# Exponent matmuls of the four batches merged into one, with a new layout for their row operands and three constants moved into a shared buffer

A Trainium2 kernel in raw Bass, reviewed for correctness before it was run.

## The reference

~~~python
import numpy as np
import jax
import jax.numpy as jnp
def _softmax(x, axis=-1):
    return jax.nn.softmax(x, axis=axis)
def _gelu(x):
    return jax.nn.gelu(x, approximate=True)
def _silu(x):
    return jax.nn.silu(x)
def _sigmoid(x):
    return jax.nn.sigmoid(x)
def _layernorm(x, axis=-1, eps=1e-05):
    m = jnp.mean(x, axis=axis, keepdims=True)
    v = jnp.var(x, axis=axis, keepdims=True)
    return (x - m) / jnp.sqrt(v + eps)
def _scatter_add(tgt, idx, src, axis=0):
    return tgt.at[idx].add(src)
def _segment_sum(src, seg, n):
    return jax.ops.segment_sum(src, seg, n)
kernel_name = 'mk_seq_preln_d1_jaxref_r8_11cc29'
def setup_inputs(seed: int=0):
    np.random.seed(seed)
    _w = jnp.asarray
    def _L0_attn_setup():
        import jax, jax.numpy as jnp
        import numpy as np
        B, S, HID = (2, 256, 512)
        H, P, N, G, K = (128, 64, 128, 8, 4)
        INTER = H * P
        CONV_DIM = INTER + 2 * G * N
        CHUNK = 128
        EPS = 1e-05
        DT_MIN, DT_MAX = (0.0, 100.0)
        def _segsum(a):
            c = a.shape[-1]
            s = jnp.cumsum(a, axis=-1)
            diff = s[..., :, None] - s[..., None, :]
            mask = jnp.tril(jnp.ones((c, c), dtype=bool))
            return jnp.where(mask, diff, -jnp.inf)
        key = jax.random.key(seed)
        ks = jax.random.split(key, 4)
        proj = INTER + CONV_DIM + H
        return {'x': jax.random.normal(ks[0], (B, S, HID), jnp.float32), 'in_proj_w': jax.random.normal(ks[1], (proj, HID), jnp.float32) * 0.02, 'conv_w': jax.random.normal(ks[2], (CONV_DIM, 1, K), jnp.float32) * 0.2, 'conv_b': jnp.zeros((CONV_DIM,), jnp.float32), 'dt_bias': jnp.ones((H,), jnp.float32), 'A_log': jnp.log(jnp.arange(1, H + 1, dtype=jnp.float32)), 'D': jnp.ones((H,), jnp.float32), 'norm_w': jnp.ones((INTER,), jnp.float32), 'out_proj_w': jax.random.normal(ks[3], (HID, INTER), jnp.float32) * 0.02}
    _L0_attn_in = _L0_attn_setup()
    def _L0_ffn_setup():
        import jax, jax.numpy as jnp
        import numpy as np
        BS = 128
        FP8_MAX = 448.0
        def act_quant(x):
            T, K = x.shape
            xb = x.reshape(T, K // BS, BS)
            amax = jnp.max(jnp.abs(xb), axis=-1)
            scale = amax / FP8_MAX + 1e-12
            xq = (xb / scale[:, :, None]).reshape(T, K)
            return (xq, scale)
        def linear_dsv3(x, wq, w_scale):
            T, K = x.shape
            N = wq.shape[0]
            xq, xs = act_quant(x)
            xdq = (xq.reshape(T, K // BS, BS) * xs[:, :, None]).reshape(T, K)
            wdq = (wq.reshape(N // BS, BS, K // BS, BS) * w_scale[:, None, :, None]).reshape(N, K)
            return xdq @ wdq.T
        key = jax.random.key(seed)
        ks = jax.random.split(key, 4)
        DIM, INTER = (512, 1792)
        def make_qweight(k, n, m):
            w = jax.random.normal(k, (n, m), dtype=jnp.float32) * 0.02
            wb = w.reshape(n // BS, BS, m // BS, BS)
            amax = jnp.max(jnp.abs(wb), axis=(1, 3))
            scale = amax / FP8_MAX + 1e-12
            wq = (wb / scale[:, None, :, None]).reshape(n, m)
            return (wq, scale)
        x = jax.random.normal(ks[0], (2, 128, DIM), dtype=jnp.float32)
        w1, w1_scale = make_qweight(ks[1], INTER, DIM)
        w3, w3_scale = make_qweight(ks[2], INTER, DIM)
        w2, w2_scale = make_qweight(ks[3], DIM, INTER)
        return {'x': x, 'w1': w1, 'w1_scale': w1_scale, 'w3': w3, 'w3_scale': w3_scale, 'w2': w2, 'w2_scale': w2_scale}
    _L0_ffn_in = _L0_ffn_setup()
    _d = {'L0_attn_x': _L0_attn_in['x'], 'L0_attn_in_proj_w': _L0_attn_in['in_proj_w'], 'L0_attn_conv_w': _L0_attn_in['conv_w'], 'L0_attn_conv_b': _L0_attn_in['conv_b'], 'L0_attn_dt_bias': _L0_attn_in['dt_bias'], 'L0_attn_A_log': _L0_attn_in['A_log'], 'L0_attn_D': _L0_attn_in['D'], 'L0_attn_norm_w': _L0_attn_in['norm_w'], 'L0_attn_out_proj_w': _L0_attn_in['out_proj_w'], 'L0_ffn_w1': _L0_ffn_in['w1'], 'L0_ffn_w1_scale': _L0_ffn_in['w1_scale'], 'L0_ffn_w3': _L0_ffn_in['w3'], 'L0_ffn_w3_scale': _L0_ffn_in['w3_scale'], 'L0_ffn_w2': _L0_ffn_in['w2'], 'L0_ffn_w2_scale': _L0_ffn_in['w2_scale']}
    _x0 = _d['L0_attn_x']
    _d['L0_attn_x'] = jax.random.normal(jax.random.fold_in(jax.random.key(seed), 1), (4, 256, 512), dtype=_x0.dtype)
    del _x0
    return _d
def reference(L0_attn_x, L0_attn_in_proj_w, L0_attn_conv_w, L0_attn_conv_b, L0_attn_dt_bias, L0_attn_A_log, L0_attn_D, L0_attn_norm_w, L0_attn_out_proj_w, L0_ffn_w1, L0_ffn_w1_scale, L0_ffn_w3, L0_ffn_w3_scale, L0_ffn_w2, L0_ffn_w2_scale):
    def _L0_attn_ref(x, in_proj_w, conv_w, conv_b, dt_bias, A_log, D, norm_w, out_proj_w):
        import jax, jax.numpy as jnp
        import numpy as np
        B, S, HID = (2, 256, 512)
        H, P, N, G, K = (128, 64, 128, 8, 4)
        INTER = H * P
        CONV_DIM = INTER + 2 * G * N
        CHUNK = 128
        EPS = 1e-05
        DT_MIN, DT_MAX = (0.0, 100.0)
        def _segsum(a):
            c = a.shape[-1]
            s = jnp.cumsum(a, axis=-1)
            diff = s[..., :, None] - s[..., None, :]
            mask = jnp.tril(jnp.ones((c, c), dtype=bool))
            return jnp.where(mask, diff, -jnp.inf)
        b, s, _ = x.shape
        proj = jnp.einsum('bsd,ed->bse', x, in_proj_w)
        gate = proj[..., :INTER]
        hBC = proj[..., INTER:INTER + CONV_DIM]
        dt = proj[..., INTER + CONV_DIM:]
        xc = jnp.transpose(hBC, (0, 2, 1))
        xc = jax.lax.conv_general_dilated(xc, conv_w, (1,), [(K - 1, 0)], dimension_numbers=('NCH', 'OIH', 'NCH'), feature_group_count=CONV_DIM)
        xc = xc + conv_b[None, :, None]
        hBC = jax.nn.silu(jnp.transpose(xc, (0, 2, 1)))
        hs = hBC[..., :INTER].reshape(b, s, H, P)
        Bm = hBC[..., INTER:INTER + G * N].reshape(b, s, G, N)
        Cm = hBC[..., INTER + G * N:].reshape(b, s, G, N)
        A = -jnp.exp(A_log)
        dt = jnp.clip(jax.nn.softplus(dt + dt_bias), DT_MIN, DT_MAX)
        rep = H // G
        Bh = jnp.repeat(Bm, rep, axis=2)
        Ch = jnp.repeat(Cm, rep, axis=2)
        nc = s // CHUNK
        xch = (hs * dt[..., None]).reshape(b, nc, CHUNK, H, P)
        Bc = Bh.reshape(b, nc, CHUNK, H, N)
        Cc = Ch.reshape(b, nc, CHUNK, H, N)
        A_dt = (dt * A).reshape(b, nc, CHUNK, H).transpose(0, 3, 1, 2)
        A_cum = jnp.cumsum(A_dt, axis=-1)
        L = jnp.exp(_segsum(A_dt))
        Y_diag = jnp.einsum('bzlhn,bzshn,bhzls,bzshp->bzlhp', Cc, Bc, L, xch)
        decay_states = jnp.exp(A_cum[..., -1:] - A_cum)
        states = jnp.einsum('bzlhn,bhzl,bzlhp->bzhpn', Bc, decay_states, xch)
        states_p = jnp.concatenate([jnp.zeros_like(states[:, :1]), states], axis=1)
        A_last = jnp.pad(A_cum[..., -1], ((0, 0), (0, 0), (1, 0)))
        decay_chunk = jnp.exp(_segsum(A_last))
        new_states = jnp.einsum('bhzc,bchpn->bzhpn', decay_chunk, states_p)
        prev = new_states[:, :-1]
        Y_off = jnp.einsum('bzlhn,bzhpn,bhzl->bzlhp', Cc, prev, jnp.exp(A_cum))
        Y = (Y_diag + Y_off).reshape(b, s, H, P) + hs * D[None, None, :, None]
        y = Y.reshape(b, s, INTER)
        g = y * jax.nn.silu(gate)
        gg = g.reshape(b, s, G, INTER // G)
        var = jnp.mean(gg * gg, axis=-1, keepdims=True)
        gg = gg * jax.lax.rsqrt(var + EPS)
        out = gg.reshape(b, s, INTER) * norm_w
        return jnp.einsum('bsi,oi->bso', out, out_proj_w)
    def _L0_ffn_ref(x, w1, w1_scale, w3, w3_scale, w2, w2_scale):
        import jax, jax.numpy as jnp
        import numpy as np
        BS = 128
        FP8_MAX = 448.0
        def act_quant(x):
            T, K = x.shape
            xb = x.reshape(T, K // BS, BS)
            amax = jnp.max(jnp.abs(xb), axis=-1)
            scale = amax / FP8_MAX + 1e-12
            xq = (xb / scale[:, :, None]).reshape(T, K)
            return (xq, scale)
        def linear_dsv3(x, wq, w_scale):
            T, K = x.shape
            N = wq.shape[0]
            xq, xs = act_quant(x)
            xdq = (xq.reshape(T, K // BS, BS) * xs[:, :, None]).reshape(T, K)
            wdq = (wq.reshape(N // BS, BS, K // BS, BS) * w_scale[:, None, :, None]).reshape(N, K)
            return xdq @ wdq.T
        B, S, D = x.shape
        xf = x.reshape(-1, D)
        g = linear_dsv3(xf, w1, w1_scale)
        u = linear_dsv3(xf, w3, w3_scale)
        h = jax.nn.silu(g) * u
        y = linear_dsv3(h, w2, w2_scale)
        return y.reshape(B, S, D)
    x = L0_attn_x
    x = x + _L0_attn_ref(_layernorm(x, axis=-1), L0_attn_in_proj_w, L0_attn_conv_w, L0_attn_conv_b, L0_attn_dt_bias, L0_attn_A_log, L0_attn_D, L0_attn_norm_w, L0_attn_out_proj_w)
    x = x + _L0_ffn_ref(_layernorm(x, axis=-1), L0_ffn_w1, L0_ffn_w1_scale, L0_ffn_w3, L0_ffn_w3_scale, L0_ffn_w2, L0_ffn_w2_scale)
    return x
_drawn_inputs = setup_inputs
def setup_inputs(seed=0):
    import zlib
    import numpy as np
    out = dict(_drawn_inputs(seed))
    spreads = {'L0_attn_conv_b': (0.0, 0.1),
     'L0_attn_dt_bias': (1.0, 0.6),
     'L0_attn_D': (1.0, 0.2),
     'L0_attn_norm_w': (1.0, 0.2)}
    factors = {'L0_attn_A_log': 8.0,
     'L0_ffn_w1_scale': 8.0,
     'L0_ffn_w3_scale': 8.0,
     'L0_ffn_w2_scale': 8.0}
    for name, (base, spread) in spreads.items():
        noise = np.random.default_rng([zlib.crc32(name.encode()), seed]).standard_normal(out[name].shape)
        drawn = base * np.exp(spread * noise) if base else spread * noise
        out[name] = jnp.asarray(drawn.astype(out[name].dtype))
    for name, factor in factors.items():
        out[name] = (out[name] * factor).astype(out[name].dtype)
    return out
~~~

## The kernel before

This version passed the check below.

Parts that the change does not touch are left out, as marked.

~~~python
from contextlib import ExitStack
import concourse.bass as bass
from concourse import mybir
F32 = mybir.dt.float32
F32R = mybir.dt.float32r
BF16 = mybir.dt.bfloat16
ALU = mybir.AluOpType
ACT = mybir.ActivationFunctionType
AX = mybir.AxisListType.X
P = 128
B, S, HID = 4, 256, 512
H, HD, N, G, K = 128, 64, 128, 8, 4
INTER = H * HD
TOK = B * S
HALF = TOK // 2
TT = TOK // P
KD = HID // P
TILES = INTER // P
TPG = TILES // G
PAR = K + 3
FF = 1792
FC = 256
NFC = FF // FC
QB = 128
FP8_MAX = 448.0
EPS = 1e-5
UNITS = 6
SLOT = [0, 1, 2, 3, 0, 1]
class Tally:
    def __init__(self, sem, start, step, window=0):
        self.sem, self.start, self.step, self.win = sem, start, step, window
    def at(self, g, j, n):
        return g * (TPG * self.step + self.win) + j * self.step + (self.start + n)
    def window(self, g, n):
        return g * (TPG * self.step + self.win) + (TPG * self.step + self.start + n)
def over_tiles(eng, step, window):
    with eng.Fori(0, G - 1) as g:
        with eng.Fori(0, TPG // 2) as p:
            step(g, 2 * p, 0, True, True)
            step(g, 2 * p + 1, 1, True, True)
        window(g, True)
    with eng.Fori(0, TPG // 2 - 1) as p:
        step(G - 1, 2 * p, 0, True, True)
        step(G - 1, 2 * p + 1, 1, True, True)
    step(G - 1, TPG - 2, 0, True, False)
    step(G - 1, TPG - 1, 1, False, False)
    window(G - 1, False)
def over_chunks(eng, chunk):
    with eng.Fori(0, NFC // 2) as p:
        chunk(2 * p, 0, True)
        chunk(2 * p + 1, 1, True)
    chunk(NFC - 1, 0, False)
def mamba_ffn(nc, x, win, wdt, par, parbc, dt_bias, a_log, wout, w1, w3, w2, s1, s3, s2, out):
    rows_r = nc.dram_tensor("rows_r", (3, H, TOK), BF16, kind="Internal").ap()
    rows_l = nc.dram_tensor("rows_l", (3, H, 3 * HALF), BF16, kind="Internal").ap()
    with ExitStack() as ctx:
        def sb(name, shape, dt=F32):
            return ctx.enter_context(nc.sbuf_tensor(name, shape, dt))
        def sem(name):
            return ctx.enter_context(nc.semaphore(name))
        xhi = sb("xhi", [P, KD, TOK], F32R)
        xlo = sb("xlo", [P, KD, TOK], F32R)
        gated = sb("gated", [P, TPG, TOK])
        resid = sb("resid", [P, TT, HID])
        wo_hi = sb("wo_hi", [P, TPG, HID], F32R)
        wo_lo = sb("wo_lo", [P, TPG, HID], F32R)
        wo_raw = sb("wo_raw", [P, HID])
        w_raw = sb("w_raw", [P, 2, HID])
        w_hi = sb("w_hi", [P, 2, 2, HID], F32R)
        w_lo = sb("w_lo", [P, 2, 2, HID], F32R)
        g_hi = sb("g_hi", [P, 2, 4, P], F32R)
        g_lo = sb("g_lo", [P, 2, 4, P], F32R)
        v = sb("v", [P, 2, HALF])
        hs = sb("hs", [P, 2, TOK])
        gate = sb("gate", [P, 2, TOK])
        xdt = sb("xdt", [P, TT, P])
        M = sb("M", [P, 4, HALF])
        bc = M[:, :, :].rearrange("p (a u) f -> p a (u f)", a=2)
        cb = sb("cb", [P, 3, HALF])
        row_r = sb("row_r", [64, 2, TOK], BF16)
        row_l = sb("row_l", [64, 2, 3 * HALF], BF16)
        sq = sb("sq", [P, 2, HALF])
        sqacc = sb("sqacc", [P, TOK])
        dt = sb("dt", [P, TT, H])
        ident = sb("ident", [P, P])
        upto = sb("upto", [P, P])
        after = sb("after", [P, P])
        ones = sb("ones", [P, 1])
        par_sb = sb("par_sb", [P, TILES, PAR])
        parbc_sb = sb("parbc_sb", [P, G, 2, K + 1])
        bias_bc = sb("bias_bc", [P, H])
        nega_bc = sb("nega_bc", [P, H])
        stats = sb("stats", [P, 2, 6])
        mv = sb("mv", [P, TT, 2])
        rstd = sb("rstd", [P, TT])
        minus_half = sb("minus_half", [P, TT])
        rg = sb("rg", [P, TT])
        qs = sb("qs", [P, 2, 4])
        qr = sb("qr", [P, 2, 4])
        flat = gated[:, :, :].rearrange("p a f -> p (a f)")
        xn = flat[:, 0:2 * HID].rearrange("p (a f) -> p a f", a=2)
        pre = [flat[:, i * TOK:(i + 1) * TOK] for i in range(TPG)]
        dtv, dte, dtu, dtl, dtq, dta = pre[1:7]
        wdt_raw = pre[7][:, 0:HID]
        dt_heads = xdt[:, :, :].rearrange("p t f -> p (t f)")
        acum, rem = dtv, dtu
        rev, revrem = dte[:, 0:HALF], dte[:, HALF:TOK]
        r_part = flat[:, 4 * TOK:6 * TOK].bitcast(BF16)[:, 0:3 * TOK].rearrange("p (k f) -> p k f", k=3)
        neg_part = flat[:, 6 * TOK:8 * TOK].bitcast(BF16)[:, 0:3 * TOK].rearrange("p (k f) -> p k f", k=3)
        rev_part = pre[0].bitcast(BF16)[:, 0:3 * HALF].rearrange("p (k f) -> p k f", k=3)
        f_raw = [M[:, 0:2, :].rearrange("p a f -> p (a f)"), M[:, 2:4, :].rearrange("p a f -> p (a f)"),
                 cb[:, 0:2, :].rearrange("p a f -> p (a f)")]
        fh = flat[:, 3 * TOK:4 * TOK].rearrange("p (a f) -> p a f", a=4)
        s1_sb, s3_sb, s2_sb = [xdt[:, i, 0:NFC * 8].rearrange("p (c n k) -> p c n k", c=NFC, n=2) for i in range(3)]
        six = [wo_hi[:, 2 * i:2 * i + 2, :].rearrange("p a f -> p (a f)") for i in range(4)] + \
# ... lines 116 to 122 left out
        def bank(name):
            return ctx.enter_context(nc.psum_tensor(name, [P, HALF], F32))
        proj = [bank("proj0"), bank("proj1")]
        diff = [bank("diff0"), bank("diff1")]
        ybank = [bank("y0"), bank("y1")]
        trb = bank("trb")
        misc = bank("misc")
        xbank = proj + diff
        bc_banks = ((diff, proj), (proj, diff))
        s_x = [sem(f"x{t}_loaded") for t in range(TT)]
        s_par = sem("params_loaded")
        s_wdt = sem("wdt_loaded")
        s_ffs = sem("ffn_scales_loaded")
        s_const = sem("consts_made")
        s_wdt_split = sem("wdt_split")
        n1 = {k: sem(f"norm1_{k}") for k in ("var", "rstd", "x", "turned", "upper", "lower")}
# ... lines 139 to 209 left out
        f_acc = sem("ffn_y_added")
        block = ctx.enter_context(nc.Block())
        def halves(t, h):
            return t[:, h * HALF:(h + 1) * HALF]
        def per_batch(ap):
            return ap.rearrange("p (b s) -> p b s", b=2)
        @block.sync
        def _(sp):
            for t in range(TT):
                sp.dma_start(resid[:, t, :], x[t * P:(t + 1) * P, :]).then_inc(s_x[t], 16)
                if t == 1:
                    sp.dma_start(wdt_raw, wdt).then_inc(s_wdt, 16)
                    sp.dma_start(bias_bc[:, :], dt_bias.partition_broadcast(P)).then_inc(s_par, 16)
                    sp.dma_start(nega_bc[:, :], a_log.partition_broadcast(P)).then_inc(s_par, 16)
            sp.dma_start(par_sb[:, :, :], par).then_inc(s_par, 16)
            sp.dma_start(parbc_sb[:, :, :, :], parbc).then_inc(s_par, 16)
            def load_pair(n, before):
                for i in range(2):
                    if before is not None:
                        sp.wait_ge(split.sem, before + (i - 1))
                    sp.dma_start(w_raw[:, i, :], win[n, i, :, :]).then_inc(s_raw[i], 16)
            for n in range(3):
                load_pair(n, 2 * n if n else None)
            def load_rows(t, par_):
                o = 32 * par_
                sp.dma_start(row_r[o:o + 3, :, :], rows_r[:, bass.ds(2 * t, 2), :]).then_inc(s_rowq[par_], 16)
                sp.dma_start(row_l[o + 3:o + 6, :, :], rows_l[:, bass.ds(2 * t, 2), :]).then_inc(s_rowq[par_], 16)
            for k in range(3):
                sp.wait_ge(s_part[k], 3)
                sp.dma_start(rows_r[k, :, :], r_part[:, k, :]).then_inc(s_rows, 16)
                sp.dma_start(rows_l[k, :, HALF:2 * HALF], rev_part[:, k, :]).then_inc(s_rows, 16)
                for z in range(2):
                    sp.dma_start(rows_l[k, :, 2 * z * HALF:(2 * z + 1) * HALF].rearrange("h (b l) -> h b l", b=B),
                                 neg_part[:, k, :].rearrange("h (b z l) -> h z b l", z=2, b=B)[:, z, :, :])\
                        .then_inc(s_rows, 16)
            sp.wait_ge(s_rows, 16 * 12)
            sp.wait_ge(s_const, 9)
            load_rows(0, 0)
            def step(g, j, par_, nxt, nxt2):
                sp.wait_ge(wolo.sem, wolo.at(g, j, 0))
                sp.dma_start(wo_raw[:, :], wout[TPG * g + j, :, :]).then_inc(woraw.sem, 16)
                if nxt:
                    sp.wait_ge(dready.sem, dready.at(g, j, 1))
                    load_rows(TPG * g + j + 1, 1 - par_)
                if nxt2:
                    load_pair(9 * g + j + 3, split.at(g, j, 0))
            def window(g, nxt):
                if nxt:
                    load_pair(9 * g + 11, split.window(g, 0))
# ... lines 259 to 261 left out
            def load_ffn(c, first):
                for w, src in enumerate((w1, w3, w2)):
# ... lines 264 to 266 left out
                    sp.dma_start(f_raw[w], src[c, :, :]).then_inc(f_ld[w], 16)
            sp.dma_start(s1_sb[:, :, :, :], s1.partition_broadcast(P)).then_inc(s_ffs, 16)
            sp.dma_start(s3_sb[:, :, :, :], s3.partition_broadcast(P)).then_inc(s_ffs, 16)
            sp.dma_start(s2_sb[:, :, :, :], s2.partition_broadcast(P)).then_inc(s_ffs, 16)
            load_ffn(0, True)
            with sp.Fori(1, NFC) as c:
                load_ffn(c, False)
            for t in range(TT):
                sp.wait_ge(f_acc, TT * (NFC - 1) + t + 3)
                sp.dma_start(out[t * P:(t + 1) * P, :], resid[:, t, :]).then_inc(s_out, 16)
            sp.wait_ge(s_out, 16 * TT)
        @block.gpsimd
        def _(pool):
            e = nc.gpsimd
            pool.sem_inc(gdone.sem, 2)
            pool.sem_inc(sacc.sem, 2)
            pool.sem_inc(glo.sem, 2)
            pool.sem_inc(wolo.sem, 1)
            e.memset(ident[:, :], 0.0).then_inc(s_const, 1)
            e.memset(upto[:, :], 1.0).then_inc(s_const, 1)
            e.memset(after[:, :], 1.0).then_inc(s_const, 1)
            e.memset(minus_half[:, :], -0.5).then_inc(s_const, 1)
            pool.wait_ge(s_const, 4)
            e.affine_select(out=ident[:, :], in_=ident[:, :], compare_op=ALU.not_equal, fill=1.0,
                            base=0, pattern=[[-1, P]], channel_multiplier=1).then_inc(s_const, 1)
            e.affine_select(out=upto[:, :], in_=upto[:, :], compare_op=ALU.is_ge, fill=0.0,
                            base=0, pattern=[[1, P]], channel_multiplier=-1).then_inc(s_const, 1)
            e.affine_select(out=after[:, :], in_=after[:, :], compare_op=ALU.is_gt, fill=0.0,
                            base=0, pattern=[[-1, P]], channel_multiplier=1).then_inc(s_const, 1)
            def roots(n, at, first, count):
                pool.wait_ge(n["var"], at)
                cols = slice(first, first + count)
                e.tensor_tensor(rstd[:, cols], rstd[:, cols], minus_half[:, cols], ALU.pow).then_inc(n["rstd"], 1)
            roots(n1, 1, 0, TT // 2)
            roots(n1, 2, TT // 2, TT // 2)
            e.memset(row_r[:, :, :], 1.0).then_inc(s_const, 1)
            e.memset(row_l[:, :, :], 1.0).then_inc(s_const, 1)
            e.memset(ones[:, :], 1.0).then_inc(s_const, 1)
            e.memset(sqacc[:, :], 0.0).then_inc(zeroed.sem, 1)
            pool.wait_ge(s_wdt_split, 1)
            e.tensor_tensor(wo_lo[:, 0, :], wdt_raw, wo_hi[:, 0, :].bitcast(F32), ALU.subtract)\
                .then_inc(s_wdt_split, 1)
            def split_piece(slot, i, parts):
                pool.wait_ge(upper.sem, parts + (i + 1))
                e.tensor_tensor(w_lo[:, slot, i, :], w_raw[:, i, :],
                                w_hi[:, slot, i, :].bitcast(F32), ALU.subtract).then_inc(split.sem, 1)
            def split_pair(slot, parts):
                for i in range(2):
                    split_piece(slot, i, parts)
            split_pair(0, 0)
            split_pair(1, 2)
            wholes = ((acum, rem, r_part), (rev, revrem, rev_part))
            for i, (whole, rest, parts) in enumerate(wholes):
                pool.wait_ge(s_part[0], i + 1)
# ... lines 321 to 326 left out
            def step(g, j, par_, nxt, nxt2):
                if nxt2:
                    split_pair(par_, split.at(g, j, 0))
                pool.wait_ge(wohi.sem, wohi.at(g, j, 1))
                e.tensor_tensor(wo_lo[:, bass.ds(j, 1), :].rearrange("p a f -> p (a f)"), wo_raw[:, :],
                                wo_hi[:, bass.ds(j, 1), :].rearrange("p a f -> p (a f)").bitcast(F32),
                                ALU.subtract).then_inc(wolo.sem, 1)
                pool.wait_ge(ghi.sem, ghi.at(g, 0, 0))
                pool.wait_ge(glo.sem, glo.at(g, 0, 0))
                for h in range(2):
                    pool.wait_ge(ysum.sem, ysum.at(g, j, h + 1))
                    pool.wait_ge(taken.sem, taken.at(g, j, 0))
                    e.tensor_tensor(gated[:, bass.ds(j, 1), h * HALF:(h + 1) * HALF],
                                    hs[:, par_:par_ + 1, h * HALF:(h + 1) * HALF],
                                    gate[:, par_:par_ + 1, h * HALF:(h + 1) * HALF], ALU.mult)\
                        .then_inc(gdone.sem, 1)
                for h in range(2 if nxt else 0):
# ... lines 344 to 346 left out
                    one = gated[:, bass.ds(j, 1), h * HALF:(h + 1) * HALF]
                    e.tensor_tensor(sq[:, h:h + 1, :], one, one, ALU.mult).then_inc(sqs.sem, 1)
                pool.wait_ge(zeroed.sem, zeroed.at(g, 0, 0))
                for h in range(2):
# ... lines 351 to 382 left out
            def dequantise(c, w):
                sc = (s1_sb, s3_sb, s2_sb)[w]
                pool.wait_ge(f_ld[w], 16 * c + 16)
                if w < 2:
                    raw = f_raw[w].rearrange("p (k n f) -> p n k f", k=KD, n=2)
                    scale = sc[:, bass.ds(c, 1), :, :].rearrange("p a n k -> p (a n) k")
                else:
                    raw = f_raw[w].rearrange("p (k n f) -> p k n f", k=2, n=4)
                    scale = sc[:, bass.ds(c, 1), :, :].rearrange("p a k n -> p (a k) n")
                shape = list(raw.shape)
                e.tensor_tensor(raw, raw, scale.unsqueeze(3).broadcast_to(shape), ALU.mult).then_inc(f_deq, 1)
            def ffn_lower(c, par_, w):
                pool.wait_ge(f_hid, 3 * c + w + 1)
# ... lines 396 to 406 left out
        def _(act):
# ... lines 408 to 413 left out
                       xbank[t % 4][:, :].rearrange("p (k f) -> p k f", k=KD)).then_inc(n["upper"], 1)
            def upper_pair(slot, n):
                for i in range(2):
                    act.wait_ge(s_raw[i], 16 * n + 16)
                    e.copy(w_hi[:, slot, i, :], w_raw[:, i, :]).then_inc(upper.sem, 1)
            act.wait_ge(s_wdt, 16)
            e.copy(wo_hi[:, 0, :], wdt_raw).then_inc(s_wdt_split, 1)
            upper_pair(0, 0)
            for t in range(TT):
                x_upper(n1, t)
            upper_pair(1, 1)
            act.wait_ge(s_par, 64)
            e.activation(nega_bc[:, :], nega_bc[:, :], ACT.Exp).then_inc(s_expa, 1)
            for h in range(2):
                act.wait_ge(s_dtp, h + 1)
                e.copy(halves(dt_heads, h), ybank[h][:, :]).then_inc(s_dtc, 1)
            def tap3(h, weights, nready, vfree, banks=proj):
                act.wait_ge(ready.sem, nready)
                if vfree is not None:
                    act.wait_ge(silu.sem, vfree)
                act.wait_ge(s_halved, 2)
                act.sem_inc(s_held_a)
                e.activation(v[:, h, :], banks[h][:, :], ACT.Identity, bias=weights(K), scale=weights(K - 1))\
                    .then_inc(tap.sem, 1)
            def tile_weights(t):
                return lambda k: par_sb[:, bass.ds(t, 1), k:k + 1].rearrange("p a b -> p (a b)")
            def bc_weights(g, i):
                return lambda k: parbc_sb[:, bass.ds(g, 1), i, k:k + 1].rearrange("p a b -> p (a b)")
            def hs_tanh(dst, h, ntaken):
                act.wait_ge(taken.sem, ntaken)
# ... lines 444 to 449 left out
            tap3(1, w, 2, None)
            act.wait_ge(s_dtv, 2)
            e.activation(dte, dtv, ACT.Abs).then_inc(s_abs, 1)
            act.wait_ge(s_abs, 1)
            e.activation(dtq, dte, ACT.Tanh, scale=0.5).then_inc(s_th, 1)
            act.wait_ge(s_th, 1)
            e.activation(dte, dte, ACT.Exp, scale=-1.0).then_inc(s_exp, 1)
            hs_tanh(hs[:, 0, :], 0, 1)
            hs_tanh(hs[:, 0, :], 1, 2)
# ... lines 459 to 476 left out
            e.copy(r_part[:, 0, :], acum).then_inc(s_part[0], 1)
            e.copy(rev_part[:, 0, :], rev).then_inc(s_part[0], 1)
            hs_tanh(bc[:, 0, :], 0, 5)
            hs_tanh(bc[:, 0, :], 1, 6)
# ... lines 481 to 484 left out
            act.wait_ge(s_rest, 2)
            e.copy(rev_part[:, 1, :], revrem).then_inc(s_part[1], 1)
            w = bc_weights(0, 1)
            tap3(0, w, 7, 3, bc_banks[0][1])
# ... lines 489 to 496 left out
            def step(g, j, par_, nxt, nxt2):
                def decay(q):
                    act.wait_ge(dready.sem, dready.at(g, j, q + 1))
                    e.activation(M[:, SLOT[q], :], diff[q % 2][:, :], ACT.Exp).then_inc(dtaken.sem, 1)
                def decays(q):
                    for n in (q, q + 1):
                        act.wait_ge(dready.sem, dready.at(g, j, n + 1))
                        if n == q:
                            act.wait_ge(yready.sem, yready.at(g, j, 0 if q == 0 else 1))
# ... lines 506 to 601 left out
        def _(pe):
# ... lines 603 to 607 left out
            CUM_AFTER = 6
# ... lines 609 to 612 left out
            def turn_x(n, t, src):
# ... lines 614 to 618 left out
                mm.then_inc(n["turned"], 1)
            pe.wait_ge(s_const, 7)
            for t in range(TT):
                turn_x(n1, t, xn[:, t % 2, :])
            pe.wait_ge(s_wdt_split, 2)
            for h in range(2):
                pe.wait_ge(n1["lower"], TT // 2 * (h + 1))
                for k in range(KD):
                    mm = three(ybank[h][:, :], wo_hi[:, 0, k * P:(k + 1) * P], wo_lo[:, 0, k * P:(k + 1) * P],
                               xhi[:, k, h * HALF:(h + 1) * HALF], xlo[:, k, h * HALF:(h + 1) * HALF],
                               k == 0, k == KD - 1)
                mm.then_inc(s_dtp, 1)
            def project(slot, piece, h, nsplit, nfree, banks=proj):
# ... lines 632 to 634 left out
                for k in range(KD):
                    mm = three(banks[h][:, :], w_hi[:, slot, piece, k * P:(k + 1) * P],
                               w_lo[:, slot, piece, k * P:(k + 1) * P],
                               xhi[:, k, h * HALF:(h + 1) * HALF], xlo[:, k, h * HALF:(h + 1) * HALF],
                               k == 0, k == KD - 1)
                mm.then_inc(ready.sem, 1)
# ... lines 641 to 646 left out
            for h in range(2):
                pe.wait_ge(s_dtc, h + 1)
                for c in range(TT // 2):
                    first = h * HALF + c * P
                    mm = e.transpose(dt_turned[h][:, c * P:(c + 1) * P], dt_heads[:, first:first + P], ident[:, :])
                mm.then_inc(s_dtt, 1)
            for n in range(1, CUM_AFTER + 1):
                first_unit(n)
            pe.wait_ge(s_dta, 1)
            for c in range(TT):
                mm = e.matmul(ybank[c // 4][:, (c % 4) * P:(c % 4 + 1) * P], dta[:, c * P:(c + 1) * P],
                              upto[:, :], start=True, stop=True)
            mm.then_inc(s_cum, 1)
            for b in range(B):
                mm = e.matmul(misc[:, b * P:(b + 1) * P], dta[:, 2 * b * P:(2 * b + 1) * P],
                              after[:, :], start=True, stop=True)
            mm.then_inc(s_cum, 1)
            for n in range(CUM_AFTER + 1, 8):
                first_unit(n)
            def cbs(nsilu):
                pe.wait_ge(silu.sem, nsilu)
                for b in range(B):
                    first, second = 2 * b * P, (2 * b + 1) * P
                    cols = slice(b * P, (b + 1) * P)
                    e.matmul(diff[0][:, cols], bc[:, 0, first:first + P], bc[:, 1, first:first + P], start=True, stop=True)
                    e.matmul(diff[1][:, cols], bc[:, 0, first:first + P], bc[:, 1, second:second + P], start=True, stop=True)
                    mm = e.matmul(misc[:, cols], bc[:, 0, second:second + P], bc[:, 1, second:second + P], start=True, stop=True)
                mm.then_inc(cbr.sem, 1)
            pe.wait_ge(s_cumread, 3)
            cbs(6)
            def step(g, j, par_, nxt, nxt2):
                o = 32 * par_
                t = hs[:, par_, :]
                def turn(h):
                    pe.wait_ge(silu.sem, silu.at(g, j, h - 1) if par_ else silu.at(g, j, 0))
                    pe.wait_ge(xdts.sem, xdts.at(g, j, h))
                    for c in range(4):
                        mm = e.transpose(trb[:, c * P:(c + 1) * P],
                                         t[:, h * HALF + c * P:h * HALF + (c + 1) * P], ident[:, :])
                    mm.then_inc(turned.sem, 1)
                def exponents(q):
                    kind, head = q // 2, q % 2
                    pe.wait_ge(dtaken.sem, dtaken.at(g, j, q - 1))
                    for b in range(B):
                        lc = (2 * b + (kind > 0)) * P
                        mm = e.matmul(diff[q % 2][:, b * P:(b + 1) * P],
                                      row_l[o:o + 6, head, kind * HALF + b * P:kind * HALF + (b + 1) * P],
                                      row_r[o:o + 6, head, lc:lc + P], start=True, stop=True)
                    mm.then_inc(dready.sem, 1)
                def unit(n):
                    project(1 - par_, n // 2, n % 2, split.at(g, j, n // 2 - 1), taken.at(g, j, n - 1))
                def y_first():
                    pe.wait_ge(mdone.sem, mdone.at(g, j, 2))
                    pe.wait_ge(xdts.sem, xdts.at(g, j, 2))
                    pe.wait_ge(ysum.sem, ysum.at(g, j, 0))
                    pe.wait_ge(oadded.sem, oadded.at(g, 0, 0))
                    for b in range(B):
                        for head in range(2):
                            mm = e.matmul(ybank[b // 2][head * HD:(head + 1) * HD, (b % 2) * S:(b % 2) * S + P],
                                          xdt[:, 2 * b, head * HD:(head + 1) * HD],
                                          M[:, SLOT[head], b * P:(b + 1) * P], start=True, stop=True)
                    mm.then_inc(yready.sem, 1)
                def y_second():
                    pe.wait_ge(mdone.sem, mdone.at(g, j, 6))
                    for b in range(B):
                        for part in range(2):
                            for head in range(2):
                                mm = e.matmul(
                                    ybank[b // 2][head * HD:(head + 1) * HD, (b % 2) * S + P:(b % 2 + 1) * S],
                                    xdt[:, 2 * b + part, head * HD:(head + 1) * HD],
                                    M[:, SLOT[2 + 2 * part + head], b * P:(b + 1) * P],
                                    start=(part == 0), stop=(part == 1))
                        if b % 2:
                            mm.then_inc(yready.sem, 1)
                turn(0)
                pe.wait_ge(s_rowq[par_], (TPG * 16) * g + 16 * j + (32 - 16 * par_))
                pe.wait_ge(cbd.sem, cbd.at(g, 0, 0))
                exponents(0)
                exponents(1)
                if nxt:
                    unit(0)
                turn(1)
                exponents(2)
                exponents(3)
                if nxt:
                    unit(1)
                y_first()
                exponents(4)
                exponents(5)
                if nxt:
                    unit(2)
                    unit(3)
                y_second()
            def window(g, nxt):
                if nxt:
                    for n in range(4):
                        if n == 2:
                            pe.wait_ge(dtaken.sem, dtaken.window(g, 0))
                        project(1, n // 2, n % 2, split.window(g, n // 2 - 1), taken.window(g, min(n - 1, 0)),
                                bc_banks[1][n // 2])
                pe.wait_ge(s_const, 10)
                pe.wait_ge(sacc.sem, sacc.window(g, 0))
                for t in range(TT):
                    mm = e.matmul(misc[:, t:t + 1], sqacc[:, t * P:(t + 1) * P], ones[:, :], start=True, stop=True)
                mm.then_inc(varr.sem, 1)
                pe.wait_ge(wolo.sem, wolo.window(g, 0))
                pe.wait_ge(ysum.sem, ysum.window(g, 0))
                for i in range(16):
                    t, kk = i // 2, i % 2
                    pe.wait_ge(glo.sem, glo.window(g, i + 1))
                    if kk == 0 and t >= 2:
                        pe.wait_ge(oadded.sem, oadded.window(g, t - 1))
                    for k in range(4):
# ... lines 760 to 812 left out
        def _(dve):
# ... lines 814 to 855 left out
            x_lower(n1, TT - 1)
            dve.wait_ge(s_par, 64)
            e.tensor_scalar(par_sb[:, :, 0:K + 1], par_sb[:, :, 0:K + 1], 0.5, None, ALU.mult).then_inc(s_halved, 1)
            e.tensor_scalar(parbc_sb[:, :, :, :], parbc_sb[:, :, :, :], 0.5, None, ALU.mult).then_inc(s_halved, 1)
            def conv_rest(h, weights, ntap, nconv, between=(), banks=proj):
                dve.wait_ge(tap.sem, ntap)
                dst, src = per_batch(v[:, h, :]), per_batch(banks[h][:, :])
                for d in range(1, K):
                    if d > 1:
                        dve.wait_ge(convs.sem, nconv + (d - 1))
                    e.scalar_tensor_tensor(dst[:, :, d:S], src[:, :, 0:S - d], weights(K - 1 - d),
                                           dst[:, :, d:S], ALU.mult, ALU.add)\
                        .then_inc(taken.sem if d == K - 1 else convs.sem, 1)
                    if d <= len(between):
                        between[d - 1]()
            def tile_weights(t):
                return lambda k: par_sb[:, bass.ds(t, 1), k:k + 1].rearrange("p a b -> p (a b)")
            def bc_weights(g, i):
                return lambda k: parbc_sb[:, bass.ds(g, 1), i, k:k + 1].rearrange("p a b -> p (a b)")
            def hs_silu(dst, h, ntanh):
                dve.wait_ge(tanh.sem, ntanh)
                e.scalar_tensor_tensor(halves(dst, h), halves(dst, h), 1.0, v[:, h, :], ALU.add, ALU.mult)\
                    .then_inc(silu.sem, 1)
            def gate_silu(dst, h, ntanh):
                dve.wait_ge(tanh.sem, ntanh)
                e.scalar_tensor_tensor(halves(dst, h), halves(dst, h), 1.0, proj[h][:, :], ALU.add, ALU.mult)\
                    .then_inc(taken.sem, 1)
            def bc_tile(g, i, t0, c0, k0, banks):
                w = bc_weights(g, i)
                for h in range(2):
                    conv_rest(h, w, t0 + 2 * i + h + 1, c0 + 4 * i + 2 * h, banks=banks)
                for h in range(2):
                    hs_silu(bc[:, i, :], h, k0 + 2 * i + h + 1)
            w = tile_weights(0)
            conv_rest(0, w, 1, 0)
            dt_turned = (trb, misc)
            for h in range(2):
                dve.wait_ge(s_dtt, h + 1)
                e.tensor_tensor(halves(dtv, h).rearrange("p (t f) -> p t f", t=4),
                                dt_turned[h][:, :].rearrange("p (t f) -> p t f", t=4),
                                bias_bc[:, :].unsqueeze(1).broadcast_to([P, 4, H]), ALU.add).then_inc(s_dtv, 1)
            conv_rest(1, w, 2, 2)
            dve.wait_ge(s_exp, 1)
            e.tensor_scalar(dtu, dte, 1.0, None, ALU.add).then_inc(s_u, 1)
            hs_silu(hs[:, 0, :], 0, 1)
            hs_silu(hs[:, 0, :], 1, 2)
            gate_silu(gate[:, 0, :], 0, 3)
            dve.wait_ge(s_u, 1)
            link(e.scalar_tensor_tensor(dte, dtu, -1.0, dte, ALU.add, ALU.subtract))
            link(e.scalar_tensor_tensor(dtq, dtq, 1.0, dte, ALU.add, ALU.mult))
            dve.wait_ge(s_ln, 1)
            link(e.scalar_tensor_tensor(dtq, dtq, -0.5, dtl, ALU.mult, ALU.add))
            link(e.scalar_tensor_tensor(dtq, dtv, 0.0, dtq, ALU.max, ALU.add))
            dt_flat = dt[:, :, :].rearrange("p t f -> p (t f)")
            link(e.tensor_scalar(dt_flat, dtq, 100.0, 0.0, ALU.min, ALU.max))
            dve.wait_ge(s_expa, 1)
            e.scalar_tensor_tensor(dta.rearrange("p (t f) -> p t f", t=TT), dt[:, :, :], -1.0,
                                   nega_bc[:, :].unsqueeze(1).broadcast_to([P, TT, H]), ALU.mult, ALU.mult)\
                .then_inc(s_dta, 1)
            gate_silu(gate[:, 0, :], 1, 4)
            bc_tile(0, 0, 2, 4, 4, bc_banks[0][0])
            bc_tile(0, 1, 2, 4, 4, bc_banks[0][1])
            def cbs_kept(ncb):
                dve.wait_ge(cbr.sem, ncb)
                mask = upto[:, :].unsqueeze(1).broadcast_to([P, B, P])
                for kind, src in enumerate((diff[0], diff[1], misc)):
                    if kind == 1:
                        ins = e.tensor_copy(cb[:, kind, :], src[:, :])
                    else:
                        ins = e.tensor_tensor(cb[:, kind, :].rearrange("p (b f) -> p b f", b=B),
                                              src[:, :].rearrange("p (b f) -> p b f", b=B), mask, ALU.mult)
                    ins.then_inc(cbd.sem, 1)
            cbs_kept(1)
            def step(g, j, par_, nxt, nxt2):
                t = TPG * g + j
                y = hs[:, par_, :]
                def times_dt(h):
# ... lines 933 to 936 left out
                    dst = xdt[:, 4 * h:4 * h + 4, :].rearrange("p c (a f) -> p c a f", a=2)
                    scale = dt[:, 4 * h:4 * h + 4, bass.ds(2 * t, 2)].unsqueeze(3).broadcast_to([P, 4, 2, HD])
                    e.tensor_tensor(dst, src, scale, ALU.mult).then_inc(xdts.sem, 1)
                def weigh(q):
                    if q // 2 == 1:
# ... lines 942 to 944 left out
                    if q == 0:
                        dve.wait_ge(cbd.sem, cbd.at(g, 0, 0))
                    e.tensor_tensor(M[:, SLOT[q], :], M[:, SLOT[q], :], cb[:, q // 2, :], ALU.mult)\
                        .then_inc(mdone.sem, 1)
                w = tile_weights(t + 1)
# ... lines 950 to 968 left out
                for h in range(2):
                    dve.wait_ge(yready.sem, yready.at(g, j, h + 2))
                    e.scalar_tensor_tensor(halves(y, h), halves(y, h), own(K + 1), ybank[h][:, :],
                                           ALU.mult, ALU.add).then_inc(ysum.sem, 1)
            def window(g, nxt):
                if nxt:
# ... lines 975 to 981 left out
                dve.wait_ge(rroot.sem, rroot.window(g, 1))
                e.tensor_scalar(rg[:, :], rg[:, :], 0.5, None, ALU.mult).then_inc(rdone.sem, 1)
                dve.wait_ge(rdone.sem, rdone.window(g, 2))
                for t in range(TT):
                    dve.wait_ge(gused.sem, gused.window(g, 2 * t + 2))
                    dve.wait_ge(oadded.sem, oadded.window(g, t - 1))
                    e.scalar_tensor_tensor(resid[:, t, :], ybank[t % 2][:, :], rg[:, t:t + 1], resid[:, t, :],
                                           ALU.mult, ALU.add).then_inc(oadded.sem, 1)
                    if t == 3 and nxt:
                        cbs_kept(cbr.window(g, 1))
# ... lines 992 to 1023 left out
            CHAIN = 5
# ... lines 1025 to 1041 left out
            def chunk(c, par_, nxt):
# ... lines 1043 to 1046 left out
                def add_y(t):
                    dve.wait_ge(f_y, TT * c + t + 3)
                    dve.wait_ge(f_acc, TT * c + t + 2)
                    e.tensor_tensor(resid[:, t, :], resid[:, t, :], ybank[t % 2][:, :], ALU.add).then_inc(f_acc, 1)
                for t in range(TT):
                    h_lower(t)
# ... lines 1053 to 1060 left out
def kernel(**inputs):
# ... lines 1062 to 1093 left out
    for name, val in ordered.items():
        val = _np.ascontiguousarray(val)
        arrays[f"in_{name}"] = val
        args.append(nc.dram_tensor(f"in_{name}", val.shape, _mybir.dt.from_np(val.dtype), kind="ExternalInput").ap())
    args.append(nc.dram_tensor("out_0", (TOK, HID), _mybir.dt.float32, kind="ExternalOutput").ap())
# ... lines 1099 to 1102 left out
~~~

## The change

Each `exponents(q)` used four small matmuls, one per batch, with six contraction rows. The change does all four batches with one 512-column matmul. Three rows of `row_l` stay at one against the loaded parts of the cumulative sum, and twelve rows carry the three parts of the subtracted term per batch against 0/1 batch indicators in `row_r`. `rows_l` in DRAM is laid out by batch so that four partitions load per DMA. To pay for the larger `row_r`, `after`, `bias_bc` and `nega_bc` move into `sq`, which is idle during the prologue.

~~~diff
--- before.py
+++ after.py
@@ -51,9 +51,9 @@
         chunk(2 * p + 1, 1, True)
     chunk(NFC - 1, 0, False)
 def mamba_ffn(nc, x, win, wdt, par, parbc, dt_bias, a_log, wout, w1, w3, w2, s1, s3, s2, out):
     rows_r = nc.dram_tensor("rows_r", (3, H, TOK), BF16, kind="Internal").ap()
-    rows_l = nc.dram_tensor("rows_l", (3, H, 3 * HALF), BF16, kind="Internal").ap()
+    rows_l = nc.dram_tensor("rows_l", (3, B, H, 3, P), BF16, kind="Internal").ap()
     with ExitStack() as ctx:
         def sb(name, shape, dt=F32):
             return ctx.enter_context(nc.sbuf_tensor(name, shape, dt))
         def sem(name):
@@ -76,21 +76,19 @@
         xdt = sb("xdt", [P, TT, P])
         M = sb("M", [P, 4, HALF])
         bc = M[:, :, :].rearrange("p (a u) f -> p a (u f)", a=2)
         cb = sb("cb", [P, 3, HALF])
-        row_r = sb("row_r", [64, 2, TOK], BF16)
-        row_l = sb("row_l", [64, 2, 3 * HALF], BF16)
+        row_r = sb("row_r", [P, 2, 2, TOK], BF16)
+        row_l = sb("row_l", [P, 2, 2, 3 * P], BF16)
         sq = sb("sq", [P, 2, HALF])
+        after, bias_bc, nega_bc = [sq[:, 0, i * P:(i + 1) * P] for i in range(3)]
         sqacc = sb("sqacc", [P, TOK])
         dt = sb("dt", [P, TT, H])
         ident = sb("ident", [P, P])
         upto = sb("upto", [P, P])
-        after = sb("after", [P, P])
         ones = sb("ones", [P, 1])
         par_sb = sb("par_sb", [P, TILES, PAR])
         parbc_sb = sb("parbc_sb", [P, G, 2, K + 1])
-        bias_bc = sb("bias_bc", [P, H])
-        nega_bc = sb("nega_bc", [P, H])
         stats = sb("stats", [P, 2, 6])
         mv = sb("mv", [P, TT, 2])
         rstd = sb("rstd", [P, TT])
         minus_half = sb("minus_half", [P, TT])
@@ -218,10 +216,10 @@
             for t in range(TT):
                 sp.dma_start(resid[:, t, :], x[t * P:(t + 1) * P, :]).then_inc(s_x[t], 16)
                 if t == 1:
                     sp.dma_start(wdt_raw, wdt).then_inc(s_wdt, 16)
-                    sp.dma_start(bias_bc[:, :], dt_bias.partition_broadcast(P)).then_inc(s_par, 16)
-                    sp.dma_start(nega_bc[:, :], a_log.partition_broadcast(P)).then_inc(s_par, 16)
+                    sp.dma_start(bias_bc, dt_bias.partition_broadcast(P)).then_inc(s_par, 16)
+                    sp.dma_start(nega_bc, a_log.partition_broadcast(P)).then_inc(s_par, 16)
             sp.dma_start(par_sb[:, :, :], par).then_inc(s_par, 16)
             sp.dma_start(parbc_sb[:, :, :, :], parbc).then_inc(s_par, 16)
             def load_pair(n, before):
                 for i in range(2):
@@ -230,21 +228,24 @@
                     sp.dma_start(w_raw[:, i, :], win[n, i, :, :]).then_inc(s_raw[i], 16)
             for n in range(3):
                 load_pair(n, 2 * n if n else None)
             def load_rows(t, par_):
-                o = 32 * par_
-                sp.dma_start(row_r[o:o + 3, :, :], rows_r[:, bass.ds(2 * t, 2), :]).then_inc(s_rowq[par_], 16)
-                sp.dma_start(row_l[o + 3:o + 6, :, :], rows_l[:, bass.ds(2 * t, 2), :]).then_inc(s_rowq[par_], 16)
+                sp.dma_start(row_r[0:3, par_, :, :], rows_r[:, bass.ds(2 * t, 2), :]).then_inc(s_rowq[par_], 16)
+                for k in range(3):
+                    sp.dma_start(row_l[3 + 4 * k:7 + 4 * k, par_, :, :].rearrange("b h f -> b (h f)"),
+                                 rows_l[k, :, bass.ds(2 * t, 2), :, :].rearrange("b h q f -> b (h q f)"))\
+                        .then_inc(s_rowq[par_], 16)
             for k in range(3):
                 sp.wait_ge(s_part[k], 3)
                 sp.dma_start(rows_r[k, :, :], r_part[:, k, :]).then_inc(s_rows, 16)
-                sp.dma_start(rows_l[k, :, HALF:2 * HALF], rev_part[:, k, :]).then_inc(s_rows, 16)
+                sp.dma_start(rows_l[k, :, :, 1, :].rearrange("b h l -> h b l"),
+                             rev_part[:, k, :].rearrange("h (b l) -> h b l", b=B)).then_inc(s_rows, 16)
                 for z in range(2):
-                    sp.dma_start(rows_l[k, :, 2 * z * HALF:(2 * z + 1) * HALF].rearrange("h (b l) -> h b l", b=B),
+                    sp.dma_start(rows_l[k, :, :, 2 * z, :].rearrange("b h l -> h b l"),
                                  neg_part[:, k, :].rearrange("h (b z l) -> h z b l", z=2, b=B)[:, z, :, :])\
                         .then_inc(s_rows, 16)
             sp.wait_ge(s_rows, 16 * 12)
-            sp.wait_ge(s_const, 9)
+            sp.wait_ge(s_const, 13)
             load_rows(0, 0)
             def step(g, j, par_, nxt, nxt2):
                 sp.wait_ge(wolo.sem, wolo.at(g, j, 0))
                 sp.dma_start(wo_raw[:, :], wout[TPG * g + j, :, :]).then_inc(woraw.sem, 16)
@@ -283,25 +284,32 @@
             pool.sem_inc(glo.sem, 2)
             pool.sem_inc(wolo.sem, 1)
             e.memset(ident[:, :], 0.0).then_inc(s_const, 1)
             e.memset(upto[:, :], 1.0).then_inc(s_const, 1)
-            e.memset(after[:, :], 1.0).then_inc(s_const, 1)
+            e.memset(after, 1.0).then_inc(s_const, 1)
             e.memset(minus_half[:, :], -0.5).then_inc(s_const, 1)
             pool.wait_ge(s_const, 4)
             e.affine_select(out=ident[:, :], in_=ident[:, :], compare_op=ALU.not_equal, fill=1.0,
                             base=0, pattern=[[-1, P]], channel_multiplier=1).then_inc(s_const, 1)
             e.affine_select(out=upto[:, :], in_=upto[:, :], compare_op=ALU.is_ge, fill=0.0,
                             base=0, pattern=[[1, P]], channel_multiplier=-1).then_inc(s_const, 1)
-            e.affine_select(out=after[:, :], in_=after[:, :], compare_op=ALU.is_gt, fill=0.0,
+            e.affine_select(out=after, in_=after, compare_op=ALU.is_gt, fill=0.0,
                             base=0, pattern=[[-1, P]], channel_multiplier=1).then_inc(s_const, 1)
             def roots(n, at, first, count):
                 pool.wait_ge(n["var"], at)
                 cols = slice(first, first + count)
                 e.tensor_tensor(rstd[:, cols], rstd[:, cols], minus_half[:, cols], ALU.pow).then_inc(n["rstd"], 1)
             roots(n1, 1, 0, TT // 2)
             roots(n1, 2, TT // 2, TT // 2)
-            e.memset(row_r[:, :, :], 1.0).then_inc(s_const, 1)
-            e.memset(row_l[:, :, :], 1.0).then_inc(s_const, 1)
+            e.memset(row_r[:, :, :, :], 0.0).then_inc(s_const, 1)
+            e.memset(row_l[:, :, :, :], 0.0).then_inc(s_const, 1)
+            pool.wait_ge(s_const, 9)
+            e.memset(row_l[0:3, :, :, :], 1.0).then_inc(s_const, 1)
+            columns = row_r[:, :, :, :].rearrange("p a h (b f) -> p (a h) b f", b=B)
+            for k in range(3):
+                pool.wait_ge(s_const, 10 + k)
+                e.affine_select(out=columns, in_=columns, compare_op=ALU.not_equal, fill=1.0, base=-3 - 4 * k,
+                                pattern=[[0, 4], [-1, B], [0, S]], channel_multiplier=1).then_inc(s_const, 1)
             e.memset(ones[:, :], 1.0).then_inc(s_const, 1)
             e.memset(sqacc[:, :], 0.0).then_inc(zeroed.sem, 1)
             pool.wait_ge(s_wdt_split, 1)
             e.tensor_tensor(wo_lo[:, 0, :], wdt_raw, wo_hi[:, 0, :].bitcast(F32), ALU.subtract)\
@@ -422,9 +430,9 @@
             for t in range(TT):
                 x_upper(n1, t)
             upper_pair(1, 1)
             act.wait_ge(s_par, 64)
-            e.activation(nega_bc[:, :], nega_bc[:, :], ACT.Exp).then_inc(s_expa, 1)
+            e.activation(nega_bc, nega_bc, ACT.Exp).then_inc(s_expa, 1)
             for h in range(2):
                 act.wait_ge(s_dtp, h + 1)
                 e.copy(halves(dt_heads, h), ybank[h][:, :]).then_inc(s_dtc, 1)
             def tap3(h, weights, nready, vfree, banks=proj):
@@ -658,9 +666,9 @@
                               upto[:, :], start=True, stop=True)
             mm.then_inc(s_cum, 1)
             for b in range(B):
                 mm = e.matmul(misc[:, b * P:(b + 1) * P], dta[:, 2 * b * P:(2 * b + 1) * P],
-                              after[:, :], start=True, stop=True)
+                              after, start=True, stop=True)
             mm.then_inc(s_cum, 1)
             for n in range(CUM_AFTER + 1, 8):
                 first_unit(n)
             def cbs(nsilu):
@@ -674,9 +682,8 @@
                 mm.then_inc(cbr.sem, 1)
             pe.wait_ge(s_cumread, 3)
             cbs(6)
             def step(g, j, par_, nxt, nxt2):
-                o = 32 * par_
                 t = hs[:, par_, :]
                 def turn(h):
                     pe.wait_ge(silu.sem, silu.at(g, j, h - 1) if par_ else silu.at(g, j, 0))
                     pe.wait_ge(xdts.sem, xdts.at(g, j, h))
@@ -686,14 +693,12 @@
                     mm.then_inc(turned.sem, 1)
                 def exponents(q):
                     kind, head = q // 2, q % 2
                     pe.wait_ge(dtaken.sem, dtaken.at(g, j, q - 1))
-                    for b in range(B):
-                        lc = (2 * b + (kind > 0)) * P
-                        mm = e.matmul(diff[q % 2][:, b * P:(b + 1) * P],
-                                      row_l[o:o + 6, head, kind * HALF + b * P:kind * HALF + (b + 1) * P],
-                                      row_r[o:o + 6, head, lc:lc + P], start=True, stop=True)
-                    mm.then_inc(dready.sem, 1)
+                    at_l = row_r[:, par_, head, :].rearrange("p (b z l) -> p z b l", b=B, z=2)[:, int(kind > 0), :, :]
+                    e.matmul(diff[q % 2][:, :].rearrange("p (b l) -> p b l", b=B),
+                             row_l[:, par_, head, kind * P:(kind + 1) * P], at_l,
+                             start=True, stop=True).then_inc(dready.sem, 1)
                 def unit(n):
                     project(1 - par_, n // 2, n % 2, split.at(g, j, n // 2 - 1), taken.at(g, j, n - 1))
                 def y_first():
                     pe.wait_ge(mdone.sem, mdone.at(g, j, 2))
@@ -718,9 +723,9 @@
                                     start=(part == 0), stop=(part == 1))
                         if b % 2:
                             mm.then_inc(yready.sem, 1)
                 turn(0)
-                pe.wait_ge(s_rowq[par_], (TPG * 16) * g + 16 * j + (32 - 16 * par_))
+                pe.wait_ge(s_rowq[par_], (TPG * 32) * g + 32 * j + (64 - 32 * par_))
                 pe.wait_ge(cbd.sem, cbd.at(g, 0, 0))
                 exponents(0)
                 exponents(1)
                 if nxt:
@@ -743,9 +748,9 @@
                         if n == 2:
                             pe.wait_ge(dtaken.sem, dtaken.window(g, 0))
                         project(1, n // 2, n % 2, split.window(g, n // 2 - 1), taken.window(g, min(n - 1, 0)),
                                 bc_banks[1][n // 2])
-                pe.wait_ge(s_const, 10)
+                pe.wait_ge(s_const, 14)
                 pe.wait_ge(sacc.sem, sacc.window(g, 0))
                 for t in range(TT):
                     mm = e.matmul(misc[:, t:t + 1], sqacc[:, t * P:(t + 1) * P], ones[:, :], start=True, stop=True)
                 mm.then_inc(varr.sem, 1)
@@ -892,9 +897,9 @@
             for h in range(2):
                 dve.wait_ge(s_dtt, h + 1)
                 e.tensor_tensor(halves(dtv, h).rearrange("p (t f) -> p t f", t=4),
                                 dt_turned[h][:, :].rearrange("p (t f) -> p t f", t=4),
-                                bias_bc[:, :].unsqueeze(1).broadcast_to([P, 4, H]), ALU.add).then_inc(s_dtv, 1)
+                                bias_bc.unsqueeze(1).broadcast_to([P, 4, H]), ALU.add).then_inc(s_dtv, 1)
             conv_rest(1, w, 2, 2)
             dve.wait_ge(s_exp, 1)
             e.tensor_scalar(dtu, dte, 1.0, None, ALU.add).then_inc(s_u, 1)
             hs_silu(hs[:, 0, :], 0, 1)
@@ -909,9 +914,9 @@
             dt_flat = dt[:, :, :].rearrange("p t f -> p (t f)")
             link(e.tensor_scalar(dt_flat, dtq, 100.0, 0.0, ALU.min, ALU.max))
             dve.wait_ge(s_expa, 1)
             e.scalar_tensor_tensor(dta.rearrange("p (t f) -> p t f", t=TT), dt[:, :, :], -1.0,
-                                   nega_bc[:, :].unsqueeze(1).broadcast_to([P, TT, H]), ALU.mult, ALU.mult)\
+                                   nega_bc.unsqueeze(1).broadcast_to([P, TT, H]), ALU.mult, ALU.mult)\
                 .then_inc(s_dta, 1)
             gate_silu(gate[:, 0, :], 1, 4)
             bc_tile(0, 0, 2, 4, 4, bc_banks[0][0])
             bc_tile(0, 1, 2, 4, 4, bc_banks[0][1])
~~~

## The check

The check is the build for the chip, then a run in the instruction-level simulator with its race detector on. The run must end, and the outputs must be finite and agree with the reference within bounds. The ways it can end:

A. it passes
B. a data race: two accesses to the same memory (SBUF, PSUM or DRAM) that nothing orders, a PSUM bank conflict among them
C. a semaphore race: a wait that different increments can meet, or an increment or clear that is not ordered with a wait and can change what the wait sees
D. deadlock or hang: instructions wait on each other for ever, whether the build finds the cycle, the simulator stops, or the run times out
E. NaN or inf turns up in an output or on the way
F. wrong values: finite, but they differ from the reference by more than the check allows
G. a read of memory that was never written or still holds another tile's data, or an access out of bounds
H. the build refuses the kernel: no space, an operand or instruction that the hardware rules do not allow, or a check of the builder such as low-precision accumulation
I. the chip stops the program with an error

## The review, before the run

**Algebra of the merged matmul.** Rows 0–2 hold ones in `row_l` and the three parts in `row_r`. Row 3+4k+b holds part k of batch b in `row_l`. The `affine_select` value is p − 3 − 4k − b, so `row_r` gets 1.0 exactly on partition 3+4k+b in batch b's 256 columns. The pattern `[[0, 4], [-1, B], [0, S]]` matches `columns`, which is [P, 4, 4, 256]. Output (s, b·l) is therefore the sum of the r parts plus batch b's l parts, as before.

`at_l` selects chunk z = `int(kind > 0)`, which equals the old `lc`. `kind * P` selects q = 0, 1, 2, and these were written from z=0, rev and z=1, as in the old thirds.

**Uninitialised or non-finite operands.** The contraction now spans 128 partitions. Both tensors are set to 0.0 whole, then rows 0–2 of `row_l` to 1.0, so rows 15–127 are zero on both sides. `A_log` times 8 gives |A| up to 128^8, about 7e16. Cumulative sums near 1e19–1e20 stay finite in BF16, so zero times a foreign batch's value is zero.

**Numerics.** Diagonal cancellation must be exact at these magnitudes. The nonzero terms keep their order (r hi, mid, lo, then l hi, mid, lo) with zeros between them. Partial sums are multiples of the last bit of a 24-bit value, so they cancel exactly.

**`s_const`.** Four memsets give 4, three selects 7, two row memsets 9, the ones rows 10, three selects 13, and `ones` 14. The Pool waits at 9, 10, 11 and 12 cover each overwrite. SP waits 13 before `load_rows(0, 0)`, and PE waits 14 before reading `ones`. The earlier 7 still covers `ident`, `upto` and `after`.

**`s_rowq`.** One load is now four DMAs, 64 counts. For even j the need is 256g + 32j + 64; for odd j it is 256g + 32j + 32. The new expression gives both. The last value is 2048, from 32 loads of 64.

A buffer is reloaded only after `dready.at(g, j, 1)`. By then PE has passed the previous tile's six exponents and its wait on that semaphore. The Pool memsets reach PE through SP's wait, the DMA and `s_rowq`.

**Aliasing into `sq`: least trusted place.** The three views use columns 0–383 of `sq[:, 0, :]` and are disjoint. The first visible overwrite is Pool's `e.tensor_tensor(sq[:, h:h+1, :], one, one, ALU.mult)` in tile 0, after `ysum.at(g, j, h + 1)`.
- `after`: PE reads it before `s_cum`, then waits `s_cumread`, and much later signals `yready`, which DVE needs before `ysum`.
- `bias_bc`: read under `s_dtv`, which ACT waits for; ACT then signals `s_exp` to DVE, before `ysum`.
- `nega_bc`: ACT's in-place Exp is closed by `s_expa`. DVE's read is closed by `s_dta`, which PE waits for.

All three reads precede the overwrite. An early hidden use of `sq` would break this, but the visible layer norm uses `stats`, `mv` and `xn`.

**DMA shapes.** The `rows_l` stores are [128, 4, 128] on both sides with a contiguous last dimension. Three times four stores still match `16 * 12`. Loads are [4, 768] on both sides, and both merges are contiguous. The highest head slice is 126–127, and partitions end at 14.

**Build.** `row_r` grows from 4 to 8 KiB and `row_l` shrinks from 6 to 3 KiB. The three removed tensors free 1.5 KiB, so use falls by 0.5 KiB. The matmul has 4×128 = 512 moving columns and fills one PSUM bank, within the limit the Trainium skill's "PSUM — Partial Sum Buffer" gives. Output and moving operand are both [128, 4, 128]. Small doubts remain over BF16 `affine_select` and the extra dynamic DMAs on SP.

**Unchanged.** `dready` still gets one increment per exponent, and the `dtaken` waits are as before.

Chances: A 85%, B 4%, C 1%, D 2%, E 1%, F 3%, G 1%, H 3%, I 0%.

Forecast: A

## The result

The version passed the check. It also gave the right result on a Trainium2 chip.

## Which parts matter

Each of these was run through the same check:

- the change without its part at lines 91 to 236 (from `bias_bc = sb("bias_bc", [P, H])`) of the kernel before: was refused by the build ("AssertionError: in_.size() = 6144, out.size() = 12288 in_.shape = (3, 2, 1024), out.shape = (3, 2, 2, 1024) /   line 1104, in kernel: mamba_ffn(nc, *args) /   line 216, in mamba_ffn: @block.sync")
- the change without its part at lines 240 to 287 (from `sp.dma_start(rows_l[k, :, HALF:2 * HALF], rev_part[:, k, :]).then_inc(`) of the kernel before: was refused by the build ("IndexError: slice (Some(512), Some(1024), None) for dimension 2 is out of range [0, 128] for [3, 4, 128, 3, 128] /   line 1103, in kernel: mamba_ffn(nc, *args) /   line 214, in mamba_ffn: @block.sync")
- the change without its part at lines 294 to 426 (from `e.affine_select(out=after[:, :], in_=after[:, :], compare_op=ALU.is_gt`) of the kernel before: deadlocked ("DeadlockException: Deadlock detected! / simulate(): machine quiescent with 6 timeline(s) still parked — deadlock: /   core 0 I-522: parked on SemWait { wait: SyncWait { sync_type: semaphore, id: 154, ant_name: Some("w_upper"), wait_mode: sem_ge_reg, wait_value: None, wait_reg: Some("Pool_tmp_519") }, receive_overhead_ns: 35 }")

## Why

The change holds because four agreements all hold: row layout, initial values, semaphore totals, and the lifetime of the reused `sq`.

**Row layout.** `load_rows` puts part k of batch b on partition 3+4k+b of `row_l`. The `affine_select` calls use base `-3 - 4 * k`, channel multiplier 1 and -1 per batch, so they put 1.0 on the same partition of `row_r`, in batch b's 256 columns only. Rows 0–2 of `row_l` are ones against the three loaded parts in `row_r`. Each output column thus gets the three parts loaded into `row_r` and its own batch's three parts from `row_l`. An offset of one in `base` would pair columns with the wrong rows and give wrong values (not run).

**Initial values.** The matmul now contracts all 128 partitions. `e.memset(row_r[:, :, :, :], 0.0)` and its partner make rows 15–127 zero on both sides. With the old fill of 1.0, those 113 rows alone would add 113 to every exponent (not run). With no fill at all, memory that was never written would be read (not run).

**`s_const`.** Pool's increments are now 4 + 3 + 2 + 1 + 3 + 1 = 14. SP waits for 13 before `load_rows(0, 0)`, and PE waits for 14 before reading `ones`.

The run without lines 294 to 426 shows that these totals belong together. There Pool's prologue stops at 4 + 3 + 2 + 1 = 10. In SP's code `sp.wait_ge(s_const, 13)` stands before `load_rows(0, 0)` and before every `load_pair` of the tile loop, so SP can issue none of them. ACT's `upper_pair` waits for `s_raw`, which those loads raise. Pool comes later in its own code to `pool.wait_ge(upper.sem, parts + (i + 1))`. The message names Pool parked on "w_upper" with the value in a register. SP's own stop is worked out from the counts, because the message prints one of six parked timelines. ACT's loop body is left out, so that link is inferred from its prologue helper.

**`s_rowq`.** A tile's rows now take four DMAs, 64 counts. Tile t = 8g + j needs 32t + 64 when even and 32t + 32 when odd, which is what the new expression gives. The old expression would have let tile 0 go at 32 of 64, with half the counts still outstanding (not run). A slot is loaded again only after `dready.at(g, j, 1)`. PE reaches that count after all exponents of the tile that last used the slot.

**Aliases in `sq`.** The three constants occupy columns 0–383 of `sq[:, 0, :]`. The first visible write to `sq` as a product follows Pool's wait for `ysum`. That lies behind `yready` on PE, hence behind the matmuls that read `after` and PE's wait for `s_dta`, which closes DVE's read of `nega_bc`. The read of `bias_bc` is closed by `s_dtv`, through ACT's `s_exp`. Another write to those columns during the prologue could have raced or overwritten a constant (not run). The passing run with the race detector on speaks against such a write in the omitted lines.

**The other two part runs.** Leaving out lines 91 to 236 or 240 to 287 was refused on shapes: 6144 elements against 12288, and a slice from 512 in a dimension of 128. They show that the load and store code must change with the tensors. They test no ordering and no arithmetic.

No run isolates the zero fill, the `s_rowq` totals or the aliases. For these the evidence is the full version's pass plus the counts above.

## On a chip

This version also gave the right result on a Trainium2 chip, so the build, the operands and the arithmetic are confirmed there for that run. One run does not prove that every overlap is ordered: the Trainium skill's "DMA: Bandwidth & Descriptors" states that only the full semaphore count means the data has landed, and for the row operands that rests on the `s_rowq` counts in the code. The `s_const` counts order Pool's fills, which are not DMAs.

## The review in hindsight

The forecast was right. The deciding step was to trace the batch indicator to partition 3+4k+b on both operands, and then to count `s_const` to 14 and `s_rowq` to 64 per tile. It followed each `sq` alias from its last read to Pool's first product and said that omitted lines could hide an earlier use. The run without lines 294 to 426 bears out the `s_const` count: ten increments cannot meet a wait for 13.

One real weakness is the numerics paragraph. It says the nonzero terms "keep their order" and that partial sums "cancel exactly", but nothing printed states the order in which the array sums contraction rows. The result agrees with the claim without showing it.

The 4% on a race and 3% on a refusal fit the places it named as not closed by reading: omitted uses of `sq`, BF16 `affine_select` and the extra dynamic DMAs on SP. That was fair.

## What to carry to other kernels

When several small matmuls become one with indicator rows, write the partition formula for both operands, check that every contraction row that carries no term is set to zero in both, and check that values met by a zero indicator are finite. Then recount each semaphore whose producer gained or lost an instruction and compare every wait on it; here the new waits without the new increments deadlocked, and the message named a semaphore other than the one that was short. For constants moved into a scratch buffer, follow the last read of each through semaphores to the next write of those bytes, and check that no earlier use of the buffer overlaps the constants' lifetime.
